# A change to a kernel

A Trainium2 kernel in raw Bass. Each change is traced through the code before it is run; then its result is given, and at the end why.

## The inputs

The reference program's inputs, by name, type and shape:

~~~text
x: float32 [4, 512, 512]
ctx_1024: float32 [4, 512, 256]
L0_attn_w_atten: float32 [1536, 512]
L0_attn_w_proj: float32 [512, 512]
L0_xattn_Wq: float32 [128, 256]
L0_xattn_bq: float32 [128]
L0_xattn_Wk: float32 [128, 256]
L0_xattn_bk: float32 [128]
L0_ffn_W_router: float32 [512, 8]
L0_ffn_We_gate: float32 [8, 512, 352]
L0_ffn_We_up: float32 [8, 512, 352]
L0_ffn_We_down: float32 [8, 352, 512]
L0_ffn_Ws_gate: float32 [512, 704]
L0_ffn_Ws_up: float32 [512, 704]
L0_ffn_Ws_down: float32 [704, 512]
~~~

## The kernel

This version passes the check below. Parts that the changes do not touch are left out, as marked.

~~~python
from contextlib import ExitStack
import numpy as np
import concourse.bass as bass
from concourse import mybir
P = 128
F32 = mybir.dt.float32
F32R = mybir.dt.float32r
I32 = mybir.dt.int32
ALU = mybir.AluOpType
ACT = mybir.ActivationFunctionType
AX_X = mybir.AxisListType.X
BATCHES, TOKENS, DIM = 4, 512, 512
CTX = 256
HEADS, HDIM = 16, 32
EXPERTS, EDIM = 8, 352
SHARED = 2
SLOTS = EXPERTS + SHARED
TT = TOKENS // P
TILES = BATCHES * TT
CC = DIM // P
GROUPS = HEADS * HDIM // P
GH = P // HDIM
STEPS = GROUPS * TT
ALL_STEPS = BATCHES * STEPS
ALL_GROUPS = BATCHES * GROUPS
LEAST = 2
ROUTED_TILES = 2 * TILES + 2 * (EXPERTS - 2)
SLOT_COLS = ROUTED_TILES + 2
GU_SIZE, D_SIZE = SLOTS * 2 * DIM * EDIM, SLOTS * EDIM * DIM
EXP_LAG, INVERT_LAG, TURN_LAG, WEIGH_LAG = 1, 2, 3, 4
HCHUNKS = [(f * P, min(P, EDIM - f * P)) for f in range((EDIM + P - 1) // P)]
NF = len(HCHUNKS)
EPS = 1e-5
SCALE = float(HDIM) ** -0.5
MASKED = -1e30
LOWEST = -3e38
PLACES = STEPS * GH
DRAINED = BATCHES * PLACES + 20
QUERIES, KEYS = (-1, -1, 1, 1), (3, 5, 7, 7)
ROPE_RAW, ROPE_SUM = (1, 7), (8, 9)
FIRST_QUERIES, FIRST_KEYS = (45, 45, 46, 47), (50, 51, 51, 52)
FIRST_ROPE_RAW, FIRST_ROPE_SUM = (47, 53), (51, 55)
VALUES = ((-5, -5, -3, -3), (8, 9, 10, 10), (11, 12, 12, 14), (27, 27, 28, 29))
VALUE_COPIES = (-3, 10, 14, 29)
LN1 = dict(stats=(22, 25, 27, 29), variance=(34,), scale=(37, 37, 40, 40), turn=(41, 41, 42, 42), copy=(41, 41, 43, 43))
CROSS = dict(
    project=((17, 18, 19, 19), (23, 24, 25, 26), (22, 23, 25, 30), (30, 31, 31, 32)), add_projected=(20, 26, 31, 32),
    context=(2, 7), context_copy=(7, 9),
    energy=(10, 11, 14, 15), energy_max=(10, 11, 14, 15), energy_exp=(11, 14, 15, 21), energy_divide=(13, 18, 21, 25),
    attention_turn=(32, 34, 34, 35), attention_copy=(33, 34, 35, 35),
    second_stats=(23, 31, 31, 32), second_variance=(33,), second_scale=(36, 36, 37, 38), second_turn=(37, 38, 39, 39),
    second_copy=(38, 38, 39, 39),
    mix=((41, 42, 43, 43), (45, 46, 49, 49), (47, 47, 53, 55), (55, 55, 57, 57)), add_mixed=(44, 49, 55, 57),
    third_stats=(45, 51, 55, 58), third_variance=(59,), third_scale=(60, 60, 60, 63), third_turn=(61, 61, 62, 65),
    third_copy=(61, 62, 63, 64), store=(63,), router=(67, 67, 69, 70), route=(71, 72, 87))
LAST_CROSS = dict(
    CROSS, project=((16, 16, 17, 17), (18, 18, 19, 19), (22, 23, 25, 26), (27, 28, 29, 30)), add_projected=(18, 20, 27, 31),
    energy_exp=(11, 14, 15, 16), energy_divide=(13, 18, 19, 20), second_stats=(20, 21, 28, 31), route=(71, 72, 73))
def build(nc, x, ctxT, waT, wpT, wqT, wkT, bq, bk, wr, we, cosT, sinT, out):
    with ExitStack() as stack:
        def sb(name, shape, dt=F32):
            return stack.enter_context(nc.sbuf_tensor(name, shape, dt))
        def sem(name):
            return stack.enter_context(nc.semaphore(name))
        acc = sb("acc", [P, TILES, DIM])
        ident = sb("ident", [P, P])
        onehot = sb("onehot", [P, 2, TILES, EXPERTS])
        weight = sb("weight", [P, 2, TILES])
        slot_i = sb("slot_i", [P, 2, TILES], I32)
        first_i = sb("first_i", [P, EXPERTS + 1], I32)
        xn3_d = nc.dram_tensor("xn3_d", [BATCHES * TOKENS, DIM], F32).ap()
        y_d = nc.dram_tensor("y_d", [ROUTED_TILES * P, DIM], F32).ap()
        attention = stack.enter_context(ExitStack())
        def sb(name, shape, dt=F32):
            return attention.enter_context(nc.sbuf_tensor(name, shape, dt))
        cos_sb = sb("cos_sb", [P, TOKENS])
        sin_sb = sb("sin_sb", [P, TOKENS])
        xnT = sb("xnT", [P, CC, TOKENS])
        rope_a = [sb(f"rope_a{i}", [P, TOKENS]) for i in range(2)]
        rope_b = [sb(f"rope_b{i}", [P, TOKENS]) for i in range(2)]
        assert (2 + CC + 4) * TOKENS >= 2 * CC * EDIM + NF * DIM
        qs = sb("qs", [3 * HDIM, 2, GH, TOKENS], F32R)
        ks = sb("ks", [3 * HDIM, 2, GH, TOKENS], F32R)
        wa_sb = sb("wa_sb", [P, CC, 3 * DIM])
        mask = sb("mask", [P, TOKENS])
        v_sb = sb("v_sb", [P, TT, DIM])
        assert WEIGH_LAG == TT
        probs = [sb(f"probs{i}", [P, GH, (i + 1) * P]) for i in range(TT)]
        probsT = [sb(f"probsT{i}", [P, GH, (TT - 1 + i) * P]) for i in range(2)]
        mx = sb("mx", [P, 2, GH])
        nb = sb("nb", [P, 2, GH])
# ... lines 92 to 104 left out
            def __init__(self, name):
                self.stats = sb(name + "_stats", [P, TT, 6])
                self.mv = sb(name + "_mv", [P, TT, 2])
                self.veps = sb(name + "_veps", [P, TT])
                self.rstd = sb(name + "_rstd", [P, TT])
                self.stats_made = sem(name + "_stats_made")
                self.var_made = sem(name + "_var_made")
                self.root_made = sem(name + "_root_made")
                self.scaled = sem(name + "_scaled")
                self.turned = sem(name + "_turned")
                self.copied = sem(name + "_copied")
# ... lines 116 to 129 left out
        V_COLS = (0, DIM, P, DIM + P)
        def value_tile(b, t):
            if b == 1:
                return acc[:, (BATCHES - 1) * TT + t, :].rearrange("p (g n) -> p g n", g=GROUPS)
            if b == 3:
                return wa_sb[:, :, V_COLS[t]:V_COLS[t] + P]
            return v_sb[:, t, :].rearrange("p (g n) -> p g n", g=GROUPS)
        def sb(name, shape, dt=F32):
            return stack.enter_context(nc.sbuf_tensor(name, shape, dt))
# ... lines 139 to 169 left out
        G_BANK, U_BANK, HT_BANK, Y_BANK, COUNT_BANK = 0, 1, 2, 5, 7
# ... lines 171 to 184 left out
        before = sb("before", [P, TILES + 1, EXPERTS])
# ... lines 186 to 197 left out
        ps = stack.enter_context(nc.psum_tensor("ps", [P, 8, 512], F32))
        S_BANK, T_BANK, O_BANK, QK_BANK, X_BANK = 0, 2, 4, 5, 6
        FIRST_QK_BANKS = (QK_BANK, O_BANK)
        FIRST_VALUE_BANKS = (T_BANK, T_BANK + 1, QK_BANK)
        EARLY_VALUES = len(FIRST_VALUE_BANKS)
        SPLIT_PLACES = tuple(BATCHES * PLACES + at for at in (3, 5, 7, 9, 11, 13))
        CONSTS, LANE_PART = 7, 4
        SHARED_PLACES = 1 + 3 * TILES
        NEXT_SPLIT = 15
        BOTH_PLACE, COUNT_PLACE, SUM_PLACE, EXPERT_PLACE, ROW_PLACE, SLOT_PLACE = 30, 31, 32, 33, 34, 35
        COLUMN_PLACES = (36, 37)
        LANE_PLACES = (36, 37, 38, 38, 39, 39, 40, 40)
        TABLE_PLACE = 41
        LAG, STORE_LAG = 2, 5
        def shared_step(place):
            return divmod(place - 1, 3)
        INVERSE_COLS = [slice(TOKENS - P, TOKENS)] * (TT - 1) + [slice(TOKENS - 2 * P, TOKENS - P)]
        def turned_inverses(r):
            n = r - TURN_LAG
            return (([n - 1] if 0 < n <= ALL_STEPS and n % TT == 0 else []) +
                    ([n] if 0 <= n < ALL_STEPS and n % TT < TT - 1 else []))
        def step_at(place, lag):
            n = place // GH - lag
            return n if 0 <= n < ALL_STEPS else None
        def group_start(G):
            b, g = divmod(G, GROUPS)
            return b * PLACES + (g - 1) * STEPS if g else (b - 1) * PLACES
        def units_at(place, first_at, at):
            return [(G, i) for G in range(1, ALL_GROUPS) for i, when in enumerate(at if G % GROUPS else first_at)
                    if group_start(G) + when == place]
        def chunks_at(place, start, at):
            return [c for c in range(CC) if max(0, start + at[c]) == place]
        def tiles_at(place, start, at):
            return [t for t, when in enumerate(at) if start + when == place]
        def cross_at(place):
            for p in range(BATCHES):
                since = place - (p + 1) * PLACES
                if since >= 0:
                    yield p, since, LAST_CROSS if p == BATCHES - 1 else CROSS
        x_loaded = [sem(f"x_loaded{t}") for t in range(TT)]
        x_more = [sem(f"x_more{b}") for b in range(1, BATCHES)]
        WA_PARTS = ((0, P), (DIM, DIM + P), (2 * DIM, 3 * DIM), (P, DIM), (DIM + P, 2 * DIM))
# ... lines 240 to 245 left out
        v_mm = sem("v_mm")
        v_done = sem("v_done")
        qk_mm = sem("qk_mm")
        rope_raw = sem("rope_raw")
# ... lines 250 to 262 left out
        pT_mm = sem("pT_mm")
        pT_done = sem("pT_done")
        pv_mm = sem("pv_mm")
        yT_done = sem("yT_done")
        proj_first = sem("proj_first")
        proj_mm = sem("proj_mm")
# ... lines 269 to 308 left out
        def pass_wait(eng):
            eng.nop().then_inc(waited, 1)
        W_LOADS = 6
        STACK = 2 * 3 * 16
        ROUTER_LINKS = 19
        def weight_chunks(gu, d):
            return ([gu[:, i:i + 2, :] for i in range(0, 2 * CC, 2)] +
                    [d[:, 0:NF - 1, :], d[0:HCHUNKS[-1][1], NF - 1, :]])
        WC = CC + 2
        RAW = 3 * 16
        def block_range(eng, e):
            lo = eng.value_load(first_i[0:1, bass.ds(e, 1)], min_val=0, max_val=ROUTED_TILES - LEAST)
            hi = eng.value_load(first_i[0:1, bass.ds(e + 1, 1)], min_val=LEAST, max_val=ROUTED_TILES)
            return lo, hi
# ... lines 323 to 326 left out
        NCTX = CTX // P
        block = stack.enter_context(nc.Block())
        @block.sync
        def _(sp):
            def stack_part(G, i):
                stacks, parts = ((qs, (rope_b, rope_b, rope_a)), (ks, (rope_b, rope_a, rope_b)))[i]
                sp.wait_ge(rope_done, 2 * G + i + 1)
                for j, part in enumerate(parts):
                    sp.dma_start(stacks[j * HDIM:(j + 1) * HDIM, G % 2, :, :].bitcast(F32),
                                 part[i][:]).then_inc(stacked, 16)
            def load_context(p):
                sp.wait_ge(e_mm, p * TT)
                sp.dma_start(ctx_sb[:], ctx_v[:, p * NCTX:(p + 1) * NCTX, :]).then_inc(ctx_loaded, 16)
            def load_x(b):
                sp.dma_start(acc[:, b * TT:(b + 1) * TT, :], x_v[b]).then_inc(x_more[b - 1], 16)
            def store_xn3(p):
                sp.wait_ge(norm3.scaled, p * TT + TT)
                sp.dma_start(xn3_v[:, p * TT:(p + 1) * TT, :], xn[:]).then_inc(xn3_stored, 16)
            gu_v = we[0:GU_SIZE].rearrange("(r p n) -> p r n", p=P, n=EDIM)
            d_v = we[GU_SIZE:GU_SIZE + D_SIZE].rearrange("(r n) -> r n", n=DIM)
            def load_weights(s):
                if not isinstance(s, int) or s:
                    sp.wait_ge(lo_made, s * WC)
                f0, fn = HCHUNKS[-1]
                sp.dma_start(gu_raw[:], gu_v[:, bass.ds(s * (2 * CC), 2 * CC), :]).then_inc(raw_loaded, 16)
                sp.dma_start(d_raw[:, 0:NF - 1, :], d_v[bass.ds(s * EDIM, (NF - 1) * P), :]
                             .rearrange("(f p) n -> p f n", p=P)).then_inc(raw_loaded, 16)
                sp.dma_start(d_raw[0:fn, NF - 1, :], d_v[bass.ds(s * EDIM + f0, fn), :]).then_inc(raw_loaded, 16)
# ... lines 355 to 372 left out
            WEIGHTS_PLACE = group_start(ALL_GROUPS - 1) + ROPE_SUM[1]
            for place in range(DRAINED):
# ... lines 375 to 381 left out
                if place == X3_PLACE:
                    sp.wait_ge(pv_mm, 2 * STEPS)
                    load_x(3)
                if place == WEIGHTS_PLACE:
# ... lines 386 to 390 left out
            def load_tokens(j):
                t = j % TILES
                if j:
                    sp.wait_ge(shared.x_turned, j)
                sp.dma_start(shared.x[:], xn3_v[:, t, :]).then_inc(shared.x_loaded, 16)
            BEFORE_LAST = 8
            sp.wait_ge(yT_done, BATCHES * GROUPS)
            load_tokens(0)
            load_weights(1)
# ... lines 400 to 407 left out
            def store_tiles(e):
                lo, hi = block_range(sp, e)
                with sp.Fori(lo, hi) as j:
                    sp.wait_ge(routed.y_out, j + 2)
                    sp.dma_start(y_d[bass.ds(j * P, P), :], y_sb[:]).then_inc(y_stored, 16)
# ... lines 413 to 437 left out
        def _(pool):
# ... lines 439 to 447 left out
            nc.gpsimd.iota(iota8[:], pattern=[[0, TT], [1, EXPERTS]], base=0, channel_multiplier=0,
                           allow_small_or_imprecise_dtypes=True).then_inc(consts, 1)
            def root(norm, k):
                pool.wait_ge(norm.var_made, k + 1)
                nc.gpsimd.tensor_tensor(norm.rstd[:], norm.veps[:], power[:], ALU.pow).then_inc(norm.root_made, 1)
            def times_sine(G, i):
                low = rope_a[i]
                pool.wait_ge(rope_raw, 2 * (2 * G + i) + 1)
                nc.gpsimd.tensor_tensor(low[:], low[:], sin_sb[:], ALU.mult).then_inc(rope_sine, 1)
            def low_of_sum(G, i):
                low, high = rope_a[i], rope_b[i]
                pool.wait_ge(rope_high, 2 * G + i + 1)
                nc.gpsimd.tensor_tensor(low[:].bitcast(F32R), low[:], high[:], ALU.subtract).then_inc(rope_done, 1)
            def cross(place):
                for p, since, when in cross_at(place):
                    if since in when["second_variance"]:
                        root(norm2, p)
                    if since in when["third_variance"]:
                        root(norm3, p)
# ... lines 467 to 483 left out
            nc.gpsimd.iota(lanes[:], pattern=[[1, P]], base=0, channel_multiplier=0,
                           allow_small_or_imprecise_dtypes=True).then_inc(consts_b, 1)
            nc.gpsimd.iota(columns[:], pattern=[[1, SLOT_COLS]], base=0, channel_multiplier=0,
                           allow_small_or_imprecise_dtypes=True).then_inc(consts_b, 1)
            nc.gpsimd.memset(tri[:], 1.0).then_inc(zeroed, 1)
            nc.gpsimd.memset(ones[:], 1.0).then_inc(consts_b, 1)
            nc.gpsimd.memset(zero_row[:], 0.0).then_inc(consts_b, 1)
            nc.gpsimd.iota(tok[:], pattern=[[P, TILES]], base=0, channel_multiplier=1,
                           allow_small_or_imprecise_dtypes=True).then_inc(consts_b, 1)
            nc.gpsimd.iota(steps[:], pattern=[[0, EXPERTS], [P, TILES - LEAST]], base=LEAST * P, channel_multiplier=0,
                           allow_small_or_imprecise_dtypes=True).then_inc(consts_b, 1)
            pool.wait_ge(zeroed, 4)
            nc.gpsimd.affine_select(out=tri[:], in_=tri[:], compare_op=ALU.is_ge, fill=0.0, base=-1,
# ... lines 497 to 503 left out
            def gather(j):
                nc.gpsimd.tensor_copy(table_cur[:], table[:, bass.ds(j, 1)]).then_inc(cur_copied, 1)
                pool.wait_ge(cur_copied, j + 1)
                pass_wait(pool)
                pool.indirect_dma_start(out=routed.x[:], out_offset=None, in_=xn3_d,
                                        in_offset=bass.IndirectOffsetOnAxis(ap=table_cur[:, 0:1], axis=0))\
                    .then_inc(routed.x_loaded, 16)
# ... lines 511 to 517 left out
            for t in range(TILES):
                if t >= 2:
                    pool.wait_ge(acc_link, 2 * (t - 1))
                for k in range(2):
                    pool.indirect_dma_start(out=picked[:, t % 2, k, :], out_offset=None, in_=y_d,
                                            in_offset=bass.IndirectOffsetOnAxis(ap=slot_i[:, k, t:t + 1], axis=0))\
                        .then_inc(pick_loaded[t % 2], 16)
        @block.scalar
        def _(act):
            def copy_turned(norm, k, t, dst, bank):
                act.wait_ge(norm.turned, k * TT + t + 1)
                nc.scalar.copy(dst[:, :, t * P:(t + 1) * P],
                               ps[:, bank, :].rearrange("p (c n) -> p c n", c=CC)).then_inc(norm.copied, 1)
            def copy_first_turned(b, t):
                copy_turned(norm1, b, t, xnT, X_BANK + t % 2 if t % 2 or b == 0 else QK_BANK)
            def exponentials(n, h):
                w = (n % TT + 1) * P
                if h == 0:
                    act.wait_ge(nb_done, n + 1)
                pr = probs[n % TT][:, h, 0:w]
                nc.scalar.activation(pr, pr, ACT.Exp, bias=nb[:, n % 2, h:h + 1], scale=SCALE,
                                     accum_out=sums[:, n % 2, h:h + 1]).then_inc(exp_done, 1)
            def copy_probsT(n, h):
                w = (n % TT + 1) * P
                if n >= 2 and h == 0:
                    act.wait_ge(pv_mm, n - 1)
                act.wait_ge(pT_mm, GH * n + h + 1)
                nc.scalar.copy(probsT[n % 2][:, h, 0:w], ps[:, T_BANK + h % 2, 0:w]).then_inc(pT_done, 1)
            def copy_inverse(n):
                G, i = divmod(n, TT)
                if i == 0 and G >= 2:
                    act.wait_ge(yT_done, G - 1)
                act.wait_ge(inverse_mm, n + 1)
                nc.scalar.copy(inverseT[:, G % 2, i * P:(i + 1) * P], ps[:, T_BANK, INVERSE_COLS[i]])\
                    .then_inc(inverse_done, 1)
            def copy_values(b, t, bank):
                act.wait_ge(v_mm, b * TT + t + 1)
                nc.scalar.copy(value_tile(b, t), ps[:, bank, :].rearrange("p (g n) -> p g n", g=GROUPS)).then_inc(v_done, 1)
            def cross(place):
                for p, since, when in cross_at(place):
# ... lines 558 to 581 left out
            def high_part(n, buf, i):
                src, dst = weight_chunks(gu_raw, d_raw)[i], weight_chunks(gu_hi[buf], d_hi[buf])[i]
                nc.scalar.copy(dst, src).then_inc(hi_made, 1)
# ... lines 585 to 588 left out
            for place in range(DRAINED):
                h = place % GH
                n = step_at(place, EXP_LAG)
                if n is not None:
                    exponentials(n, h)
                n = step_at(place, TURN_LAG)
                if n is not None:
                    copy_probsT(n, h)
                if h == 0:
                    for n in turned_inverses(place // GH):
                        copy_inverse(n)
                for b in range(BATCHES):
                    for t in tiles_at(place, b * PLACES, VALUE_COPIES):
                        if b or t >= EARLY_VALUES:
                            copy_values(b, t, QK_BANK)
# ... lines 604 to 612 left out
            def split(n, buf):
                act.wait_ge(raw_loaded, n * RAW + RAW)
                for i in range(WC):
                    high_part(n, buf, i)
            def turn(path, j):
                act.wait_ge(path.x_turned, j + 1)
                nc.scalar.copy(path.xT_hi[:], ps[:, path.xT_bank, :].rearrange("p (c n) -> p c n", c=CC))\
                    .then_inc(path.xT_hi_done, 1)
            def silu(path, j):
                act.wait_ge(path.gu_mm, j + 1)
                nc.scalar.activation(sg[:], ps[:, G_BANK, 0:EDIM], ACT.Silu).then_inc(path.sg_done, 1)
            def hidden_high(path, j):
                act.wait_ge(path.hT_mm, j + 1)
                nc.scalar.copy(h_hi[:], ps[:, HT_BANK, 0:NF * P].rearrange("p (f n) -> p f n", f=NF))\
                    .then_inc(path.h_hi_done, 1)
            def put_routed(j):
                act.wait_ge(routed.y_mm, j + 1)
                act.wait_ge(y_stored, j * 16 + 16)
                nc.scalar.copy(y_sb[:], ps[:, Y_BANK, :]).then_inc(routed.y_out, 1)
            turn(shared, 0)
            for place in range(SHARED_PLACES):
                for half in range(2):
                    cross(DRAINED + 2 * place + half)
                j, step = shared_step(place)
                if j >= 0 and step == 2:
                    silu(shared, j)
                    turn(shared, j + 1)
                    if j == TILES - 1:
                        turn(routed, 0)
                if j >= 1 and step == 0:
                    hidden_high(shared, j - 1)
                if place - NEXT_SPLIT in range(WC):
# ... lines 645 to 666 left out
            for j in range(TILES, 2 * TILES):
# ... lines 668 to 673 left out
                hidden_high(shared, j)
        @block.tensor
        def _(pe):
            pe.wait_ge(consts, 3)
            def turn_tile(norm, k, t, bank):
                pe.wait_ge(norm.scaled, k * TT + t + 1)
                for c in range(CC):
                    last = nc.tensor.transpose(ps[:, bank, c * P:(c + 1) * P], xn[:, t, c * P:(c + 1) * P], ident[:])
                last.then_inc(norm.turned, 1)
            def turn_first(b, t):
                if t == 0:
# ... lines 685 to 697 left out
            def turn_second(p, t):
                if t < 2:
                    pe.wait_ge(aT_done, p * TT + t + 3)
                else:
                    pe.wait_ge(norm2.copied, p * TT + t - 1)
                turn_tile(norm2, p, t, X_BANK + t % 2)
            def turn_third(p, t):
                if t < 2:
                    pe.wait_ge(xm_added, p * TT + t + 3)
                else:
                    pe.wait_ge(norm3.copied, p * TT + t - 1)
                turn_tile(norm3, p, t, X_BANK + t % 2)
            def project_qk(G, i, chunks, bank=QK_BANK):
                b, g = divmod(G, GROUPS)
                if 0 in chunks and G:
                    if i:
                        pe.wait_ge(rope_raw, 2 * (2 * G) + 2)
                    elif g == 0:
                        pe.wait_ge(norm1.copied, b * TT + TT)
                    else:
                        pe.wait_ge(v_done, b * TT + ((EARLY_VALUES if b == 0 else 1), 3, 4)[g - 1])
                for c in chunks:
                    col = i * DIM + g * P
                    last = nc.tensor.matmul(ps[:, bank, :], wa_sb[:, c, col:col + P], xnT[:, c, :],
                                            start=(c == 0), stop=(c == CC - 1))
                if CC - 1 in chunks:
                    last.then_inc(qk_mm, 1)
            def values(b, t, chunks, bank=QK_BANK):
                if 0 in chunks and bank == QK_BANK:
                    if t == 0:
                        pe.wait_ge(rope_raw, 2 * (2 * GROUPS * b + 2))
                    elif b == 0 and t < EARLY_VALUES:
                        pe.wait_ge(rope_raw, 2)
                    elif t == 1:
                        pe.wait_ge(rope_raw, 2 * (2 * (GROUPS * b + 1) + 2))
                    elif t == 2:
                        pe.wait_ge(v_done, b * TT + 2)
                    else:
                        pe.wait_ge(rope_raw, 2 * (2 * (GROUPS * b + 2) + 2))
                for c in chunks:
                    v = nc.tensor.matmul(ps[:, bank, :], xnT[:, c, t * P:(t + 1) * P],
                                         wa_sb[:, c, 2 * DIM:3 * DIM], start=(c == 0), stop=(c == CC - 1))
                if CC - 1 in chunks:
                    v.then_inc(v_mm, 1)
            def scores(n, h):
                G, i = divmod(n, TT)
                w = max((i + 1) * P, 2 * P)
                if i == 0 and h == 0:
                    pe.wait_ge(stacked, (G + 1) * STACK)
                if n or h >= 2:
                    pe.wait_ge(s_masked, GH * n + h - 1)
                nc.tensor.matmul(ps[:, S_BANK + h % 2, 0:w], qs[:, G % 2, h, i * P:(i + 1) * P],
                                 ks[:, G % 2, h, 0:w],
                                 start=True, stop=True).then_inc(s_mm, 1)
            def turn_probs(n, h):
                pe.wait_ge(exp_done, GH * n + h + 1)
                if n or h >= 2:
                    pe.wait_ge(pT_done, GH * n + h - 1)
                if h == 2:
                    pe.wait_ge(inverse_done, n + (n % TT < TT - 1))
                for j in range(n % TT + 1):
                    last = nc.tensor.transpose(ps[:, T_BANK + h % 2, j * P:(j + 1) * P],
                                               probs[n % TT][:, h, j * P:(j + 1) * P], ident[:])
                last.then_inc(pT_mm, 1)
            def turn_inverse(n, turned):
                pe.wait_ge(inverted, n + 1)
                if turned:
                    pe.wait_ge(pT_done, GH * turned - 1 + (turned == ALL_STEPS))
                nc.tensor.transpose(ps[:, T_BANK, INVERSE_COLS[n % TT]], inverse[:, n % 2, :], ident[:])\
                    .then_inc(inverse_mm, 1)
            def weigh(n, j):
                G, i = divmod(n, TT)
                b, g = divmod(G, GROUPS)
                if j == 0:
                    pe.wait_ge(pT_done, GH * n + GH)
                    if i == 0 and G >= 1:
                        pe.wait_ge(yT_done, G)
                if g == 0 and j == i:
                    pe.wait_ge(v_done, b * TT + j + 1)
                v = value_tile(b, j)
                for h in range(GH):
                    last = nc.tensor.matmul(ps[h * HDIM:(h + 1) * HDIM, O_BANK, i * P:(i + 1) * P],
                                            v[:, g, h * HDIM:(h + 1) * HDIM],
                                            probsT[n % 2][:, h, j * P:(j + 1) * P],
                                            start=(j == 0), stop=(j == i), skip_group_check=True)
                if j == i:
                    last.then_inc(pv_mm, 1)
            def project_out(p, t, g):
                if g == 0:
                    if t < 2:
                        pe.wait_ge(e_exp, p * TT + t + 3)
                    else:
                        pe.wait_ge(proj_added, p * TT + t - 1)
                    if p == 0 and t == 0:
                        pe.wait_ge(w_loaded, 16 * W_LOADS)
                pe.wait_ge(yT_done, p * GROUPS + g + 1)
                out_mm = nc.tensor.matmul(ps[:, X_BANK + t % 2, :], yT[:, g, t * P:(t + 1) * P], wp_sb[:, g, :],
                                          start=(g == 0), stop=(g == GROUPS - 1))
                if g == 0:
                    out_mm.then_inc(proj_first, 1)
                if g == GROUPS - 1:
                    out_mm.then_inc(proj_mm, 1)
            def project_context(p, i):
                if i == 0:
                    if p == 0:
                        pe.wait_ge(w_loaded, 16 * W_LOADS)
                        pe.wait_ge(norm1.copied, 2 * TT)
                    else:
                        pe.wait_ge(norm3.copied, p * TT)
                    pe.wait_ge(ctx_loaded, p * 16 + 16)
                elif p:
                    pe.wait_ge(r_shift, p)
                w = (wq_sb, wk_sb)[i]
                for c in range(NCTX):
                    last = nc.tensor.matmul(ps[:, X_BANK + 1 - i, :], w[:, c, :], ctx_sb[:, c, :],
                                            start=(c == 0), stop=(c == NCTX - 1))
                last.then_inc(qk2_mm, 1)
            def energies(p, t):
                if t < 2:
                    pe.wait_ge(qk2_done, 2 * p + 2)
                else:
                    pe.wait_ge(e_exp, p * TT + t - 1)
                nc.tensor.matmul(ps[:, X_BANK + t % 2, :], ctx_sb[:, 0, t * P:(t + 1) * P], ctx_sb[:, 1, :],
                                 start=True, stop=True).then_inc(e_mm, 1)
            def turn_attention(p, t):
                pe.wait_ge(a_ready, p * TT + t + 1)
                if t < 2:
                    pe.wait_ge(proj_added, p * TT + t + 3)
                else:
                    pe.wait_ge(aT_done, p * TT + t - 1)
                for c in range(TT):
                    last = nc.tensor.transpose(ps[:, X_BANK + t % 2, c * P:(c + 1) * P],
                                               xn[:, t, c * P:(c + 1) * P], ident[:])
                last.then_inc(aT_mm, 1)
            def mix(p, t, chunks):
                if 0 in chunks:
# ... lines 834 to 842 left out
                for c in chunks:
                    last = nc.tensor.matmul(ps[:, X_BANK + t % 2, :], xn_xT[:, c, t * P:(t + 1) * P], attT[:, c, :],
                                            start=(c == 0), stop=(c == TT - 1))
                if TT - 1 in chunks:
                    last.then_inc(xm_mm, 1)
            def router(p, t):
                if t == 0:
                    pe.wait_ge(norm3.copied, p * TT + TT)
                for c in range(CC):
                    last = nc.tensor.matmul(ps[:, X_BANK, t * EXPERTS:(t + 1) * EXPERTS],
                                            xn_xT[:, c, t * P:(t + 1) * P], wr_sb[:, c, :],
                                            start=(c == 0), stop=(c == CC - 1))
                if t == TT - 1:
                    last.then_inc(r_mm, 1)
            def cross(place):
                for p, since, when in cross_at(place):
                    for i in tiles_at(since, 0, when["context"]):
                        project_context(p, i)
                    for t in tiles_at(since, 0, when["energy"]):
                        energies(p, t)
                    for t in range(TT):
                        for g in chunks_at(since, 0, when["project"][t]):
                            project_out(p, t, g)
                    for t in tiles_at(since, 0, when["attention_turn"]):
                        turn_attention(p, t)
                    for t in tiles_at(since, 0, when["second_turn"]):
                        turn_second(p, t)
                    for t in range(TT):
                        chunks = chunks_at(since, 0, when["mix"][t])
                        if chunks:
                            mix(p, t, chunks)
                    for t in tiles_at(since, 0, when["third_turn"]):
                        turn_third(p, t)
                    for t in tiles_at(since, 0, when["router"]):
                        router(p, t)
            for t in range(TT):
                if t >= 2:
                    pe.wait_ge(norm1.copied, t - 1)
                turn_tile(norm1, 0, t, X_BANK + t % 2)
            pe.wait_ge(norm1.copied, TT)
            for i in range(2):
                pe.wait_ge(wa_loaded[i], 16)
                project_qk(0, i, range(CC), FIRST_QK_BANKS[i])
            pe.wait_ge(wa_loaded[2], 16)
            for t, bank in enumerate(FIRST_VALUE_BANKS):
                values(0, t, range(CC), bank)
            for loaded in wa_loaded[3:]:
                pe.wait_ge(loaded, 16)
            for place in range(DRAINED):
                r, h = divmod(place, GH)
                if r < ALL_STEPS:
                    scores(r, h)
                n = step_at(place, WEIGH_LAG)
                if n is not None and h <= n % TT:
                    weigh(n, h)
                if h == 0:
                    for n in turned_inverses(r):
                        turn_inverse(n, r - TURN_LAG)
                n = step_at(place, TURN_LAG)
                if n is not None:
                    turn_probs(n, h)
                for G in range(1, ALL_GROUPS):
                    for i, at in enumerate((QUERIES, KEYS) if G % GROUPS else (FIRST_QUERIES, FIRST_KEYS)):
                        chunks = chunks_at(place, group_start(G), at)
                        if chunks:
                            project_qk(G, i, chunks)
                for b in range(BATCHES):
                    for t in range(EARLY_VALUES if b == 0 else 0, TT):
                        chunks = chunks_at(place, b * PLACES, VALUES[t])
                        if chunks:
                            values(b, t, chunks)
                for b in range(1, BATCHES):
                    for t in tiles_at(place, (b - 1) * PLACES, LN1["turn"]):
                        turn_first(b, t)
                cross(place)
            def turn(path, j):
                pe.wait_ge(path.x_loaded, j * 16 + 16)
                for c in range(CC):
                    last = nc.tensor.transpose(ps[:, path.xT_bank, c * P:(c + 1) * P], path.x[:, c * P:(c + 1) * P], ident[:])
                last.then_inc(path.x_turned, 1)
            def gate_up(path, j, buf, chunks=range(CC)):
                if chunks[0] == 0:
                    pe.wait_ge(path.xT_done, j + 1)
                for c in chunks:
                    for i, (xT, w) in enumerate(((path.xT_hi, gu_hi[buf]), (path.xT_hi, gu_lo[buf]), (path.xT_lo, gu_hi[buf]))):
                        for m, bank in enumerate((G_BANK, U_BANK)):
                            last = nc.tensor.matmul(ps[:, bank, 0:EDIM], xT[:, c, :], w[:, m * CC + c, :],
                                                    start=(c == 0 and i == 0), stop=(c == CC - 1 and i == 2))
                if chunks[-1] == CC - 1:
                    last.then_inc(path.gu_mm, 1)
            def down(path, j, buf):
                pe.wait_ge(path.hT_done, j + 1)
                for f, (f0, fn) in enumerate(HCHUNKS):
                    for i, (h, w) in enumerate(((h_hi, d_hi[buf]), (h_hi, d_lo[buf]), (h_lo, d_hi[buf]))):
                        last = nc.tensor.matmul(ps[:, Y_BANK, :], h[0:fn, f, :], w[0:fn, f, :],
                                                start=(f == 0 and i == 0), stop=(f == NF - 1 and i == 2))
                last.then_inc(path.y_mm, 1)
            def turn_hidden(path, j):
                pe.wait_ge(path.h_done, j + 1)
                for f in range(NF):
                    last = nc.tensor.transpose(ps[:, HT_BANK, f * P:(f + 1) * P], hidden[:, f * P:(f + 1) * P], ident[:])
                last.then_inc(path.hT_mm, 1)
            turn(shared, 0)
            for place in range(SHARED_PLACES):
                for half in range(2):
                    cross(DRAINED + 2 * place + half)
                if place == COUNT_PLACE:
                    pe.wait_ge(consts_b, CONSTS)
                    pe.wait_ge(both_done, 1)
                    flat = both[:].rearrange("p t e -> p (t e)")
                    nc.tensor.matmul(ps[:, COUNT_BANK, 0:P], tri[:], flat, start=True, stop=True)
                    nc.tensor.matmul(ps[:, COUNT_BANK, P:2 * P], ones[:], flat, start=True, stop=True)\
                        .then_inc(count_mm, 1)
                if place == TABLE_PLACE:
                    pe.wait_ge(columns_made, 2)
                    for i in range(2 * TILES):
                        if i % LANE_PART == 0:
                            pe.wait_ge(lanes_made, i // LANE_PART + 1)
                        last = nc.tensor.matmul(ps[:, COUNT_BANK, 2 * P:2 * P + SLOT_COLS], in_lane[:, i, :],
                                                in_column[:, i, :], start=(i == 0), stop=(i == 2 * TILES - 1))
                    last.then_inc(table_mm, 1)
                j, step = shared_step(place)
                if j >= 0 and step == 0:
                    if j == 0:
                        pe.wait_ge(lo_made, WC)
                    gate_up(shared, j, 0, range(CC // 2))
                if j >= 0 and step == 1:
                    gate_up(shared, j, 0, range(CC // 2, CC))
                    turn(shared, j + 1)
                    if j == TILES - 1:
                        turn(routed, 0)
                if j >= 0 and step == 2:
                    if j:
                        pe.wait_ge(shared.y_out, j)
# ... lines 977 to 1019 left out
        def _(dve):
            dve.wait_ge(consts, 3)
            def tile_stats(norm, b, t):
                nc.vector.bn_stats(norm.stats[:, t, :], acc[:, b * TT + t, :]).then_inc(norm.stats_made, 1)
            def variances(norm, k):
                per = 2 * TT
                dve.wait_ge(norm.stats_made, k * per + TT)
                pass_wait(dve)
                for t in range(TT):
                    nc.vector.bn_aggr(norm.mv[:, t, :], norm.stats[:, t, :]).then_inc(norm.stats_made, 1)
                dve.wait_ge(norm.stats_made, k * per + per)
                nc.vector.tensor_scalar(norm.veps[:], norm.mv[:, :, 1], EPS, None, ALU.add).then_inc(norm.var_made, 1)
            def scale(norm, k, b, t):
                if t == 0:
                    dve.wait_ge(norm.root_made, k + 1)
                nc.vector.tensor_scalar(xn[:, t, :], acc[:, b * TT + t, :], norm.mv[:, t, 0:1], norm.rstd[:, t:t + 1],
                                        ALU.subtract, ALU.mult).then_inc(norm.scaled, 1)
            swap = [i ^ GH for i in range(32)]
            def rope_products(G, i, bank=QK_BANK):
                raw, low, high = ps[:, bank, :], rope_a[i], rope_b[i]
                if G:
                    dve.wait_ge(stacked, G * STACK)
                dve.wait_ge(qk_mm, 2 * G + i + 1)
                pass_wait(dve)
                nc.vector.stream_shuffle(low[:], raw, swap).then_inc(rope_raw, 1)
                nc.vector.tensor_tensor(high[:], raw, cos_sb[:], ALU.mult).then_inc(rope_raw, 1)
            def rope_add(G, i):
                low, high = rope_a[i], rope_b[i]
                dve.wait_ge(rope_sine, 2 * G + i + 1)
                dve.wait_ge(rope_raw, 2 * (2 * G + i) + 2)
                nc.vector.tensor_tensor(low[:], low[:], high[:], ALU.add).then_inc(rope_sum, 1)
                dve.wait_ge(rope_sum, 2 * G + i + 1)
                nc.vector.tensor_copy(high[:].bitcast(F32R), low[:]).then_inc(rope_high, 1)
            def mask_and_max(n, h):
                w = (n % TT + 1) * P
                dve.wait_ge(s_mm, GH * n + h + 1)
                if n >= WEIGH_LAG:
                    dve.wait_ge(pT_mm, GH * (n - WEIGH_LAG) + h + 1)
                pass_wait(dve)
                nc.vector.tensor_tensor_reduce(probs[n % TT][:, h, 0:w], ps[:, S_BANK + h % 2, 0:w],
                                               mask[:, TOKENS - w:], 1.0, LOWEST, ALU.add, ALU.max,
                                               mx[:, n % 2, h:h + 1]).then_inc(s_masked, 1)
                if h == GH - 1:
                    dve.wait_ge(s_masked, GH * n + GH)
                    nc.vector.tensor_scalar(nb[:, n % 2, :], mx[:, n % 2, :], -SCALE, None, ALU.mult).then_inc(nb_done, 1)
            def invert(n):
                dve.wait_ge(exp_done, GH * n + GH)
                if n >= 2:
                    dve.wait_ge(inverse_mm, n - 1)
                pass_wait(dve)
                nc.vector.reciprocal(rsum[:, n % 2, :], sums[:, n % 2, :]).then_inc(rsum_done, 1)
                dve.wait_ge(rsum_done, n + 1)
                nc.vector.tensor_copy(inverse[:, n % 2, :].rearrange("p (h d) -> p h d", h=GH),
                                      rsum[:, n % 2, :].unsqueeze(2).to_broadcast([P, GH, HDIM])).then_inc(inverted, 1)
            def normalise(G):
                b, g = divmod(G, GROUPS)
                dve.wait_ge(pv_mm, G * TT + TT)
                dve.wait_ge(inverse_done, G * TT + TT)
                if b and g == 0:
                    dve.wait_ge(proj_first, b * TT)
                elif b:
                    dve.wait_ge(proj_mm, b * TT)
                pass_wait(dve)
                nc.vector.tensor_tensor(yT[:, g, :], ps[:, O_BANK, :], inverseT[:, G % 2, :], ALU.mult)\
                    .then_inc(yT_done, 1)
            def add_to_residual(p, t, ready, added):
                dve.wait_ge(ready, p * TT + t + 1)
                nc.vector.tensor_tensor(acc[:, p * TT + t, :], acc[:, p * TT + t, :], ps[:, X_BANK + t % 2, :], ALU.add)\
                    .then_inc(added, 1)
# ... lines 1089 to 1105 left out
            def energy_max(p, t):
                dve.wait_ge(e_mm, p * TT + t + 1)
                nc.vector.tensor_reduce(a_mx[:, t:t + 1], ps[:, X_BANK + t % 2, :], AX_X, ALU.max).then_inc(e_max, 1)
                dve.wait_ge(e_max, p * TT + t + 1)
                nc.vector.tensor_scalar(a_nb[:, t:t + 1], a_mx[:, t:t + 1], -1.0, None, ALU.mult).then_inc(e_nb, 1)
            def divide(p, t):
                dve.wait_ge(e_exp, p * TT + t + 1)
                nc.vector.reciprocal(a_rsum[:, t:t + 1], a_sums[:, t:t + 1]).then_inc(e_rsum, 1)
                dve.wait_ge(e_rsum, p * TT + t + 1)
                nc.vector.tensor_scalar(xn[:, t, :], xn[:, t, :], a_rsum[:, t:t + 1], None, ALU.mult).then_inc(a_ready, 1)
            def route(b, part):
                count = [(0, 1, 11)[part]]
                def link(ins):
                    count[0] += 1
                    ins.then_inc(r_link, 1)
                    dve.wait_ge(r_link, b * ROUTER_LINKS + count[0])
                def wide(m):
                    return m.unsqueeze(2).to_broadcast([P, TT, EXPERTS])
# ... lines 1124 to 1128 left out
                def pick(k, values, scratch):
                    tiles = slice(b * TT, b * TT + TT)
                    link(nc.vector.tensor_reduce(r_m[:], values, AX_X, ALU.max))
                    link(nc.vector.tensor_copy(weight[:, k, tiles], r_m[:]))
                    link(nc.vector.tensor_tensor(scratch, values, wide(r_m[:]), ALU.is_lt))
                    link(nc.vector.scalar_tensor_tensor(out=scratch, in0=scratch, scalar=float(EXPERTS),
                                                        in1=iota8[:], op0=ALU.mult, op1=ALU.add))
                    link(nc.vector.tensor_reduce(r_m[:], scratch, AX_X, ALU.min))
                    link(nc.vector.tensor_tensor(r_oh[:], iota8[:], wide(r_m[:]), ALU.is_equal))
                    link(nc.vector.tensor_copy(onehot[:, k, tiles, :], r_oh[:]))
# ... lines 1139 to 1184 left out
            def low_part(n, buf, i):
                dve.wait_ge(hi_made, n * WC + (i + 1))
                src, high, dst = (weight_chunks(gu, d)[i] for gu, d in
                                  ((gu_raw, d_raw), (gu_hi[buf], d_hi[buf]), (gu_lo[buf], d_lo[buf])))
                nc.vector.tensor_tensor(dst, src, high.bitcast(F32), ALU.subtract).then_inc(lo_made, 1)
# ... lines 1190 to 1222 left out
            def link(ins):
                count[0] += 1
                ins.then_inc(d_link, 1)
                dve.wait_ge(d_link, count[0])
            within = ps[:, COUNT_BANK, 0:P].rearrange("p (t e) -> p t e", e=EXPERTS)
            def add_choices():
                dve.wait_ge(xn3_stored, 16 * BATCHES)
                nc.vector.tensor_tensor(both[:], onehot[:, 0], onehot[:, 1], ALU.add).then_inc(both_done, 1)
                link(nc.vector.memset(before[:, 0, :], 0.0))
                link(nc.vector.memset(first[:, 0:1], 0.0))
            def count_tokens():
                dve.wait_ge(count_mm, 1)
                dve.wait_ge(consts_b, CONSTS)
                sums_to = [before[:, 1:, :], tots[:]]
                link(nc.vector.tensor_copy(sums_to[0], ps[:, COUNT_BANK, P:2 * P]
                                           .rearrange("p (t e) -> p t e", e=EXPERTS)))
                for step in range(TILES.bit_length() - 1):
                    by = 1 << step
                    src, dst = sums_to[step % 2], sums_to[1 - step % 2]
                    count[0] += 1
                    nc.vector.tensor_copy(dst[:, 0:by, :], src[:, 0:by, :]).then_inc(d_link, 1)
                    link(nc.vector.tensor_tensor(dst[:, by:, :], src[:, by:, :], src[:, 0:TILES - by, :], ALU.add))
            def place_experts():
                link(nc.vector.tensor_tensor(more[:], before[:, TILES, :].unsqueeze(2)
                                             .to_broadcast([P, EXPERTS, TILES - LEAST]), steps[:], ALU.is_gt))
                link(nc.vector.tensor_reduce(nblk[:], more[:], AX_X, ALU.add))
                link(nc.vector.tensor_scalar(nblk[:], nblk[:], float(LEAST), None, ALU.add))
                for e in range(EXPERTS):
                    link(nc.vector.tensor_tensor(first[:, e + 1:e + 2], first[:, e:e + 1], nblk[:, e:e + 1], ALU.add))
                link(nc.vector.tensor_copy(first_i[:], first[:]))
                link(nc.vector.tensor_scalar(first_row[:], first[:, 0:EXPERTS], float(P), None, ALU.mult))
            def number_rows():
                link(nc.vector.tensor_tensor(row[:], within, before[:, 0:TILES, :], ALU.add))
                link(nc.vector.tensor_tensor(row[:], row[:], first_row[:].unsqueeze(1)
                                             .to_broadcast([P, TILES, EXPERTS]), ALU.add))
            def chosen_row(k):
                link(nc.vector.tensor_tensor(both[:], onehot[:, k], row[:], ALU.mult))
                link(nc.vector.tensor_reduce(row_k[:, k, :], both[:], AX_X, ALU.add))
            def place_tokens():
                link(nc.vector.tensor_copy(slot_i[:], row_k[:]))
                link(nc.vector.tensor_scalar(place_lo[:], slot_i[:], P - 1, None, ALU.bitwise_and))
                link(nc.vector.tensor_scalar(place_hi[:], slot_i[:], P.bit_length() - 1, None,
                                             ALU.arith_shift_right))
                nc.vector.tensor_copy(lane_f[:], place_lo[:].rearrange("p k t -> p (k t)")).then_inc(slots_ready, 1)
                nc.vector.tensor_copy(column_f[:], place_hi[:].rearrange("p k t -> p (k t)")).then_inc(slots_ready, 1)
                dve.wait_ge(slots_ready, 2)
            def mark_columns(k):
                part = in_column[:, k * TILES:(k + 1) * TILES, :]
                nc.vector.tensor_tensor(part, column_f[:, k * TILES:(k + 1) * TILES].unsqueeze(2)
                                        .to_broadcast([P, TILES, SLOT_COLS]),
                                        columns[:].unsqueeze(1).to_broadcast([P, TILES, SLOT_COLS]),
                                        ALU.is_equal).then_inc(columns_marked, 1)
            def mark_lanes(part):
                at = slice(part * LANE_PART, (part + 1) * LANE_PART)
                nc.vector.tensor_tensor(in_lane[:, at, :], lane_f[:, at].unsqueeze(2).to_broadcast([P, LANE_PART, P]),
                                        lanes[:].unsqueeze(1).to_broadcast([P, LANE_PART, P]),
                                        ALU.is_equal).then_inc(lanes_made, 1)
            def turn(path, j):
                dve.wait_ge(path.xT_hi_done, j + 1)
                nc.vector.tensor_tensor(path.xT_lo[:], ps[:, path.xT_bank, :].rearrange("p (c n) -> p c n", c=CC),
                                        path.xT_hi[:].bitcast(F32), ALU.subtract).then_inc(path.xT_done, 1)
            def gate_by_up(path, j):
                dve.wait_ge(path.sg_done, j + 1)
                nc.vector.tensor_tensor(hidden[:, 0:EDIM], sg[:], ps[:, U_BANK, 0:EDIM], ALU.mult).then_inc(path.h_done, 1)
            def hidden_low(path, j):
                dve.wait_ge(path.h_hi_done, j + 1)
                nc.vector.tensor_tensor(h_lo[:], ps[:, HT_BANK, 0:NF * P].rearrange("p (f n) -> p f n", f=NF),
                                        h_hi[:].bitcast(F32), ALU.subtract).then_inc(path.hT_done, 1)
            def add_shared(j):
                dve.wait_ge(shared.y_mm, j + 1)
                if j >= TILES:
                    dve.wait_ge(shared.y_out, j - TILES + 2)
                nc.vector.tensor_tensor(acc[:, j % TILES, :], acc[:, j % TILES, :], ps[:, Y_BANK, :], ALU.add)\
                    .then_inc(shared.y_out, 1)
            def add_picked(t):
                dve.wait_ge(pick_loaded[t % 2], (t // 2) * 32 + 32)
                if t < TILES - 1:
                    dve.wait_ge(shared.y_out, TILES + t + 2)
                else:
                    dve.wait_ge(shared.y_out, t + 2)
                for k in range(2):
                    nc.vector.scalar_tensor_tensor(
                        out=acc[:, t, :], in0=picked[:, t % 2, k, :], scalar=weight[:, k, t:t + 1], in1=acc[:, t, :],
                        op0=ALU.mult, op1=ALU.add).then_inc(acc_link, 1)
                    if k == 0 or t == TILES - 1:
                        dve.wait_ge(acc_link, 2 * t + k + 1)
# ... lines 1309 to 1381 left out
def rope_tables():
    theta = (1.0 / np.float32(10000.0) ** (np.arange(0, HDIM, 2, dtype=np.float32) / np.float32(HDIM))).astype(np.float32)
    angle = np.outer(np.arange(TOKENS, dtype=np.float32), theta).astype(np.float32)
    by_feature = np.repeat(np.arange(HDIM // 2), 2)
    sign = np.tile(np.array([-1.0, 1.0], np.float32), HDIM // 2)
    cos = np.cos(angle)[:, by_feature].T
    sin = (np.sin(angle)[:, by_feature] * sign).T
    return (np.ascontiguousarray(np.repeat(cos, GH, axis=0), np.float32),
            np.ascontiguousarray(np.repeat(sin, GH, axis=0), np.float32))
def features_first(w):
    queries_keys = w[:2 * DIM].reshape(2, GROUPS, GH, HDIM, DIM).transpose(0, 1, 3, 2, 4).reshape(2 * DIM, DIM)
    return np.concatenate([queries_keys, w[2 * DIM:]]).T
def kernel(**inputs):
# ... lines 1395 to 1415 left out
    args = [nc.dram_tensor(k, v.shape, mybir.dt.from_np(v.dtype), kind="ExternalInput").ap() for k, v in arrays.items()]
    out = nc.dram_tensor("out", (BATCHES * TOKENS, DIM), F32, kind="ExternalOutput").ap()
# ... lines 1418 to 1421 left out
~~~

## The check

Each version is built for the chip and then run in the instruction-level simulator with its race detector on. The run must end, and the outputs must be finite and agree with the reference within bounds. A version can fail by a data race, a semaphore race, a deadlock, NaN or inf, wrong values, a read of memory that it has not written, or a refusal by the build. The simulator fills memory that was never written with NaN and refuses most reads of bytes that still belong to an earlier tile.

## Change 1, to the kernel above

~~~diff
--- before.py
+++ after.py
@@ -28,6 +28,7 @@
 SLOT_COLS = ROUTED_TILES + 2
 GU_SIZE, D_SIZE = SLOTS * 2 * DIM * EDIM, SLOTS * EDIM * DIM
 EXP_LAG, INVERT_LAG, TURN_LAG, WEIGH_LAG = 1, 2, 3, 4
+WEIGH_HEAD = 1
 HCHUNKS = [(f * P, min(P, EDIM - f * P)) for f in range((EDIM + P - 1) // P)]
 NF = len(HCHUNKS)
 EPS = 1e-5
@@ -765,23 +766,22 @@
                     pe.wait_ge(pT_done, GH * turned - 1 + (turned == ALL_STEPS))
                 nc.tensor.transpose(ps[:, T_BANK, INVERSE_COLS[n % TT]], inverse[:, n % 2, :], ident[:])\
                     .then_inc(inverse_mm, 1)
-            def weigh(n, j):
+            def weigh(n):
                 G, i = divmod(n, TT)
                 b, g = divmod(G, GROUPS)
-                if j == 0:
-                    pe.wait_ge(pT_done, GH * n + GH)
-                    if i == 0 and G >= 1:
-                        pe.wait_ge(yT_done, G)
-                if g == 0 and j == i:
-                    pe.wait_ge(v_done, b * TT + j + 1)
-                v = value_tile(b, j)
-                for h in range(GH):
-                    last = nc.tensor.matmul(ps[h * HDIM:(h + 1) * HDIM, O_BANK, i * P:(i + 1) * P],
-                                            v[:, g, h * HDIM:(h + 1) * HDIM],
-                                            probsT[n % 2][:, h, j * P:(j + 1) * P],
-                                            start=(j == 0), stop=(j == i), skip_group_check=True)
-                if j == i:
-                    last.then_inc(pv_mm, 1)
+                pe.wait_ge(pT_done, GH * n + GH)
+                if i == 0 and G >= 1:
+                    pe.wait_ge(yT_done, G)
+                if g == 0:
+                    pe.wait_ge(v_done, b * TT + i + 1)
+                for j in range(i + 1):
+                    v = value_tile(b, j)
+                    for h in range(GH):
+                        last = nc.tensor.matmul(ps[h * HDIM:(h + 1) * HDIM, O_BANK, i * P:(i + 1) * P],
+                                                v[:, g, h * HDIM:(h + 1) * HDIM],
+                                                probsT[n % 2][:, h, j * P:(j + 1) * P],
+                                                start=(j == 0), stop=(j == i), skip_group_check=True)
+                last.then_inc(pv_mm, 1)
             def project_out(p, t, g):
                 if g == 0:
                     if t < 2:
@@ -893,8 +893,8 @@
                 if r < ALL_STEPS:
                     scores(r, h)
                 n = step_at(place, WEIGH_LAG)
-                if n is not None and h <= n % TT:
-                    weigh(n, h)
+                if n is not None and h == WEIGH_HEAD:
+                    weigh(n)
                 if h == 0:
                     for n in turned_inverses(r):
                         turn_inverse(n, r - TURN_LAG)
~~~

### Trace

1. The hunks, in the diff's order.
   - Hunk 1 adds the Python constant `WEIGH_HEAD = 1`. It touches no buffer.
   - Hunk 2 turns `weigh(n, j)` into `weigh(n)`. The loop over `j` moves inside, and the waits on `pT_done`, `yT_done` and `v_done` all come before the first matmul. It touches `O_BANK` (bank 4), `probsT[n % 2]`, the value tiles and `pv_mm`.
   - Hunk 3 changes the call from every `h <= n % TT` to `h == WEIGH_HEAD` alone, so it moves places on the TensorE queue.

2. Matmul content. For `n` with `i = n % 4`, the old code issued `j = 0` at head 0, `j = 1` at head 1, and so on to head `i`. The new code issues all (i+1)·4 matmuls at head 1. The operands, `start=(j == 0)` and `stop=(j == i)` are the same. For i = 0 that is 4 matmuls, for i = 3 it is 16. `last.then_inc(pv_mm, 1)` still follows the matmul j = i, h = 3, once per step, so `pv_mm` still reaches n+1 after step n. `last` is always bound, because `range(i + 1)` is never empty. Legality of operands is unaltered.

3. Does the accumulation survive the new order inside bank 4? Between `j` and `j+1` of one head come matmuls of other heads, which write other 32-partition quadrants. The Trainium skill's PSUM page states that a first matmul clears written-bits over the bank on the quadrants it writes. Head h's start at j = 0 clears only quadrant h, before that quadrant's later `j`. Earlier steps' columns in the quadrant are already complete, so a cleared bit costs them nothing. The order of `j` and `h` is the same as before, so this closes.

4. The `probsT` buffers. Does `copy_probsT(n, 0)` still wait for the last reader? It has `act.wait_ge(pv_mm, n - 1)`, which means step n-2 was weighed. TensorE issues weigh(n-2) at row n+2, head 1, and turn_probs(n, 0) at row n+3, head 0. The wait is met by work issued before. For n = 2, weigh(0) is at place 17 and turn_probs(2, 0) at place 20. No cycle arises here.

5. Removing weigh from head 0 also takes away its `pe.wait_ge(pT_done, GH * n + GH)` ahead of `turn_inverse`. With turned = r-3 and n = r-4 the old wait was for 4·turned. Is `turn_inverse` still guarded? It has its own `pe.wait_ge(pT_done, GH * turned - 1 + (turned == ALL_STEPS))`. For r = 4, turned = 1 and the wait is 3: the copies of heads 0, 1, 2 of step 0 are done, head 2 being the last reader of `T_BANK`. Head 3 is read from `T_BANK + 1`, another bank. For r = 67 the wait is 256, as much as the removed one.
   The earlier reader `copy_inverse` is covered by `pe.wait_ge(inverse_done, n + (n % TT < TT - 1))` at head 2 of the preceding row. `turn_probs` at head 0 waits for 4n-1 and at head 1 for 4n by itself. This closes.

6. The `pT_done` wait of weigh at its new place: step n is weighed at place 4(n+4)+1 and needs `pT_done` ≥ 4n+4. The fourth transpose of step n was issued at place 4(n+3)+3, two places earlier, and ScalarE copies it at that same place of its own loop. No dependence on later TensorE work is added.
   The `yT_done` ≥ G wait sits at i = 0, now one head later than before. `normalise(G-1)` needs `pv_mm` 4G, which weigh(4G-1) raises in the row before, and `inverse_done` 4G, whose `turn_inverse(4G-1)` is now issued before the wait (head 0 of the same row, where the old code issued it after weigh). `turn_inverse` there needs `inverted` and `pT_done` only, neither behind this weigh. The exact place of `normalise` in the DVE loop is left out, but nothing printed makes this wait harder than before.

7. The `v_done` wait. Old: `if g == 0 and j == i: pe.wait_ge(v_done, b * TT + j + 1)`, met at head i. New: `if g == 0: pe.wait_ge(v_done, b * TT + i + 1)`, met at head 1. Places for batch 0, g = 0:
   - n = 0: place 17, needs 1. Old place 16.
   - n = 1: place 21, needs 2. Old place 21.
   - n = 2: place 25, needs 3. Old place 26.
   - n = 3: place 29, needs 4. Old place 31.
   
   For i = 2 and 3 the wait comes earlier. Who raises `v_done` to those values, and from where on the TensorE queue?

8. Values of batch 0. Tiles 0, 1, 2 are multiplied before the loop, by `for t, bank in enumerate(FIRST_VALUE_BANKS)`, giving `v_mm` = 3. Their copying lines are not among those printed, but `EARLY_VALUES` and the `v_done` wait of `project_qk` for 3 agree that they count three. So n = 0, 1, 2 have their values without any loop work.
   Tile 3 comes from `for t in range(EARLY_VALUES if b == 0 else 0, TT)` with `VALUES[3] = (27, 27, 28, 29)`. `chunks_at(27, 0, ...)` gives chunks 0 and 1, place 28 gives chunk 2, and place 29 gives chunk 3. Only `if CC - 1 in chunks: v.then_inc(v_mm, 1)` raises `v_mm` to 4, so that happens at place 29.

9. Order inside place 29 on TensorE. `divmod(29, 4)` is r = 7, h = 1. `step_at(29, WEIGH_LAG)` is 7-4 = 3, and `h == WEIGH_HEAD` holds. The loop body issues `scores(7, 1)`, then `weigh(3)`, then turn_probs(4, 1), `project_qk`, and only then `values(0, 3, [3])`.
   `weigh(3)` has G = 0, i = 3, g = 0 and executes `pe.wait_ge(v_done, 4)`. The fourth `v_done` comes from `copy_values(0, 3, QK_BANK)` at ScalarE place 29 (`VALUE_COPIES[3] = 29`), which begins with `act.wait_ge(v_mm, 4)`. The fourth `v_mm` is behind the blocked wait on the same TensorE queue.

10. Could something release it? The skill's tensor engine page allows only weight loads to be pulled ahead of matmuls in flight; matmuls stay in program order, and an explicit wait stands in front here. Another source of `v_done` would have to be an extra increment, which would break the counts `b * TT + 3` and `b * TT + 4` used by `project_qk`. The old code met this wait at place 31, two places after the last chunk. The cycle is therefore TensorE `v_done` 4 → ScalarE `v_mm` 4 → TensorE chunk 3.

11. The other batches have the same collision: for batch b, weigh(16b+3) is at place 64b+29, and `values(b, 3)` ends at 64b+29, after it. For i = 1, place 64b+21 and `VALUES[1]` ending at +10 are safe. For i = 2, place +25 against +14 is safe.

12. Weighing. The bank and buffer reuse checks in steps 3 to 6 show no race before place 29. The cycle in step 9 is independent of timing and is met in the first batch. The forecast is a deadlock at TensorE place 29, with `v_done` stuck at 3 below 4.

Verdict before the run: it deadlocks (chance of passing: 2 in 100).

### Result

The version deadlocked.

~~~text
DeadlockException: Deadlock detected!
simulate(): machine quiescent with 62 timeline(s) still parked — deadlock:
  core 0 I-3112: parked on SemWait { wait: SyncWait { sync_type: semaphore, id: 160, ant_name: Some("v_done"), wait_mode: sem_ge_imm, wait_value: Some(4), wait_reg: None }, receive_overhead_ns: 29 }
  core 0 I-505: parked on SemWait { wait: SyncWait { sync_type: semaphore, id: 162, ant_name: Some("rope_raw"), wait_mode: sem_ge_imm, wait_value: Some(13), wait_reg: None }, receive_overhead_ns: 35 }
[cut]
~~~

## Trying a fix

Step 9 found it: the parked `v_done` wait for 4 is `weigh(3)`'s at place 29, ahead of the chunk that completes tile 3. The `rope_raw` wait for 13 is Pool's `times_sine(3, 0)`, held up behind that cycle. A repair must weigh after place 29; head 2 does.

~~~diff
--- before.py
+++ after.py
@@ -29,5 +29,5 @@
 GU_SIZE, D_SIZE = SLOTS * 2 * DIM * EDIM, SLOTS * EDIM * DIM
 EXP_LAG, INVERT_LAG, TURN_LAG, WEIGH_LAG = 1, 2, 3, 4
-WEIGH_HEAD = 1
+WEIGH_HEAD = 2
 HCHUNKS = [(f * P, min(P, EDIM - f * P)) for f in range((EDIM + P - 1) // P)]
 NF = len(HCHUNKS)
~~~

Step 3 of each batch is now weighed at place 64b+30, after `values(b, 3)` ends and its copy is due at 64b+29. Step n-2 is still weighed at place 4n+10, before the transposes of step n at 4n+12, and every fourth `pv_mm` comes no later than at head 3. Increment counts and operands stay. The risk is a left-out ScalarE or VectorE wait that needs an early step's `pv_mm` at head 0 or 1. Chance of passing: 92 in 100.

The patched version passed the check.

The pass confirms that the two places which the kernel before the change left between tile 3's last chunk and the `v_done` wait for 4 are not both needed: one place later is enough. The patched version was not run on a chip. The patch cures the fault and keeps one weighing per step, giving up head 1 for every step. "A repair must weigh after place 29" is too strong: issuing `weigh` behind `turn_probs` and `values` within the place would also break the cycle. Ending tile 3 at an earlier place would not do so alone: at ScalarE place 29 `copy_probsT(4, 1)` stands before `copy_values(0, 3, QK_BANK)` and waits for `pT_mm` 18, which `turn_probs(4, 1)` raises behind `weigh(3)`. The copy would have to move earlier as well.

## Why change 1 failed

The rule comes from the code: an increment queued behind the wait that needs it never arrives. The Trainium skill's tensor engine page adds that matmuls stay in program order, and its hang page lists unsatisfiable waits as a cause, so a chip would hang too (not run). Before the change, tile 3's wait stood at head 3, behind its last chunk, so the queue had always issued that chunk first.

The trace in hindsight. The forecast was right; steps 7 to 9 decided it by comparing place 29 with the order inside the loop body. Step 6 is false where it puts `turn_inverse(4G-1)` at "head 0 of the same row, where the old code issued it after weigh". `turned_inverses(r)` gives 4G-1 at r = 4G+3, while weigh(4G) is in row 4G+4, so it precedes that weigh in both versions. Steps 9 and 10 give a true chain of needs, but they leave out the wait that ScalarE meets first: `copy_probsT(4, 1)` precedes `copy_values` at place 29 and waits for `pT_mm` 18, so ScalarE does not reach the `v_mm` wait. That is a second cycle through the same `weigh(3)`. Step 9 also names `project_qk` in place 29, where no group has a chunk. Step 8 rested on left-out copying lines for the early tiles. The patched version weighs at head 2, so its pass settles for the simulator that the loss of the head 0 wait and the new `probsT` order are harmless there.

To carry over. When work that begins with a wait is moved earlier in a place-scheduled loop, compare its new place with the places of the last chunk and of the copy that feed that semaphore, and at equal places read the order inside the loop body of each queue, with the waits that stand before the copy.
